# Decoder layer: top-k causal attention, gated experts, ternary Hadamard feed-forward

A Trainium2 kernel in Tile, and a series of changes to it. Each change is traced through the code, then its result is given.

The kernel walks nine token tiles of one or two 128-token blocks, and each tile splits into attention units `(t, c, b)` of eight heads. For each unit TensorE forms scores from a block-diagonal query buffer `qblks`, VectorE picks the top 32 keys with `max` and `match_replace`, ScalarE takes exponentials, and the weights are transposed and applied to `vms`. The generator `attention` yields five times per unit. Between yields the main loop advances the gate sums and, as far as `pace` allows, the expert products and ternary feed-forward of earlier tiles. Long-lived buffers such as `wks` and `exs` are zeroed once and reused, as is `qblks` but for `qblks[0][:, 0]`, which tile 0 writes in full; the working tiles rotate through pool slots, and recorded accesses give the semaphores between engines.

## The inputs

The reference program's inputs, by name, type and shape:

~~~text
x: float32 [16, 128, 256]
ctx_512: float32 [16, 128, 128]
itok_BxS2xS_0_7: int32 [16, 128, 128]
L0_attn_Wq: float32 [256, 256]
L0_attn_bq: float32 [256]
L0_attn_Wk: float32 [256, 256]
L0_attn_bk: float32 [256]
L0_attn_Wv: float32 [256, 256]
L0_attn_bv: float32 [256]
L0_attn_Wo: float32 [256, 256]
L0_attn_bo: float32 [256]
L0_xattn_proj_in: float32 [8, 512, 256]
L0_xattn_proj_out: float32 [8, 256, 512]
L0_ffn_weight: float32 [256, 256]
~~~

## The kernel

This version passes the check below.

~~~python
from contextlib import ExitStack
import concourse.bass as bass
import concourse.tile as tile
from concourse import mybir
from concourse.bass import ts
from concourse.masks import make_identity
from concourse._compat import with_exitstack
F32 = mybir.dt.float32
BF16 = mybir.dt.bfloat16
I32 = mybir.dt.int32
AF = mybir.ActivationFunctionType
ALU = mybir.AluOpType
AX = mybir.AxisListType
P = 128
MASKED = -1e30
TAKEN = -3e38
MAGIC = 12582912.0
def view(ap, offset, dims):
    return bass.AP(ap.tensor, ap.offset + offset, [ap.ap[0], *dims])
@with_exitstack
def decoder_kernel(ctx: ExitStack, tc: tile.TileContext, i: dict, out: bass.AP):
    nc = tc.nc
    NB, S, D = 16, 128, 256
    NH, DH, TOPK = 16, 16, 32
    E, DFF = 8, 512
    SIZES = (1, 1, 2, 2, 2, 2, 2, 2, 2)
    FIRST = [sum(SIZES[:t]) for t in range(len(SIZES))]
    NT = len(SIZES)
    TB = max(SIZES)
    T = TB * S
    DC = D // P
    FC = DFF // P
    HC = NH // DC
    NQ = S // 16
    SCALE = 1.0 / (DH ** 0.5)
    const = ctx.enter_context(tc.tile_pool(name="const", bufs=1))
    wts = ctx.enter_context(tc.tile_pool(name="wts", bufs=1))
    b1 = ctx.enter_context(tc.tile_pool(name="b1", bufs=1))
    b2 = ctx.enter_context(tc.tile_pool(name="b2", bufs=2))
    b3 = ctx.enter_context(tc.tile_pool(name="b3", bufs=3))
    PS = bass.MemoryType.PSUM
    ps = ctx.enter_context(tc.tile_pool(name="ps", bufs=4, space=PS))
    psh = ctx.enter_context(tc.tile_pool(name="psh", bufs=2, space=PS))
    pso = ctx.enter_context(tc.tile_pool(name="pso", bufs=2, space=PS))
    def psum(name, dtype=F32):
        return ps.tile([P, 512], dtype, tag="ps", name=name)
    def load(t, q):
        n, toks = SIZES[t], slice(FIRST[t] * S, (FIRST[t] + SIZES[t]) * S)
        xT = b2.tile([P, DC, T], F32, tag="xT", name=f"xT{t}")
        q.dma_start(xT[:, :, : n * S], i["xT"][:, toks].rearrange("(c p) s -> p c s", p=P))
        x = b3.tile([P, TB, D], F32, tag="x", name=f"x{t}")
        nc.sync.dma_start(x[:, :n], i["x"][toks, :].rearrange("(b p) d -> p b d", p=P))
        return xT, x
    def load_gates(t):
        n, bs = SIZES[t], slice(FIRST[t], FIRST[t] + SIZES[t])
        w = b3.tile([P, TB, S], F32, tag="ctx", name=f"ctx{t}")
        nc.sync.dma_start(w[:, :n], i["ctx_512"][bs].rearrange("b k s -> k b s"))
        k = b3.tile([P, TB, S], I32, tag="tok", name=f"tok{t}")
        nc.sync.dma_start(k[:, :n], i["itok"][bs].rearrange("b k s -> k b s"))
        return w, k
    def weight(name, loads):
        w = wts.tile([P, DC, D], F32, tag=name, name=name)
        src = i[name].rearrange("(c p) o -> p c o", p=P)
        for q, cols in loads:
            q.dma_start(w[:, :, cols], src[:, :, cols])
        return w
    bq = const.tile([P, DC], F32, name="bq")
    bk = const.tile([P, DC], F32, name="bk")
    nc.scalar.dma_start(bq, i["bq"])
    nc.scalar.dma_start(bk, i["bk"])
    wqT = weight("WqT", [(nc.sync, ts(0, P))])
    wkT = weight("WkT", [(nc.scalar, ts(0, P))])
    tc.keep_in_program_order(nc.scalar.preload_act_table_set("natural_log_exp_and_others"))
    loaded = load(0, nc.sync)
    for w, name in ((wqT, "WqT"), (wkT, "WkT")):
        nc.sync.dma_start(w[:, :, ts(1, P)], i[name].rearrange("(c p) o -> p c o", p=P)[:, :, ts(1, P)])
    wvT = weight("WvT", [(nc.sync, slice(0, D))])
    bv = const.tile([P, D], F32, name="bv")
    bo = const.tile([P, D], F32, name="bo")
    nc.scalar.dma_start(bv, i["bv"].partition_broadcast(P))
    nc.scalar.dma_start(bo, i["bo"].partition_broadcast(P))
    next_loaded = load(1, nc.sync)
    woT = weight("WoT", [(nc.sync, slice(0, D))])
    gates0 = load_gates(0)
    hada = wts.tile([P, P], F32, name="hada")
    wf = wts.tile([P, DC, D], F32, tag="Wf", name="Wf")
    w_in = wts.tile([P, E, DC, DFF], F32, name="w_in")
    w_out = wts.tile([P, E, FC, D], F32, name="w_out")
    def load_experts(es):
        for e in es:
            nc.sync.dma_start(w_in[:, e], i["w_in"][e].rearrange("(c p) d -> p c d", p=P))
            nc.sync.dma_start(w_out[:, e], i["w_out"][e].rearrange("(c p) d -> p c d", p=P))
    load_experts(range(0, 3))
    hmask = const.tile([P, HC], F32, name="hmask")
    nc.gpsimd.memset(hmask, 1.0)
    for base, step in ((0, 1), (DH - 1, -1)):
        nc.gpsimd.affine_select(
            out=hmask, in_=hmask, compare_op=ALU.is_ge, fill=0.0, base=base, pattern=[[-DH * step, HC]],
            channel_multiplier=step,
        )
    cm8 = const.tile([P, HC, 16], F32, name="cm8")
    nc.gpsimd.memset(cm8, 0.0)
    nc.gpsimd.affine_select(
        out=cm8, in_=cm8, compare_op=ALU.is_ge, fill=MASKED, base=0, pattern=[[-16, HC], [-1, 16]], channel_multiplier=1
    )
    nc.gpsimd.affine_select(
        out=cm8, in_=cm8, compare_op=ALU.is_ge, fill=0.0, base=0, pattern=[[-16, HC], [0, 16]], channel_multiplier=1
    )
    cmask = const.tile([P, 16], F32, name="cmask")
    nc.vector.tensor_reduce(cmask, cm8.rearrange("p h k -> p k h"), AX.X, ALU.add)
    ident = const.tile([P, P], F32, name="ident")
    make_identity(nc, ident)
    ident16 = const.tile([P, P], BF16, name="ident16")
    nc.gpsimd.tensor_copy(ident16, ident)
    def buffers(shape, n, name):
        return [const.tile(shape, F32, name=f"{name}{k}") for k in range(n)]
    wks = buffers([P, 768], 3, "wk")
    exs = buffers([P, 768], 2, "ex")
    pTs = buffers([P, HC, S], 2, "pT")
    vms = buffers([P, NH, 64], 4, "vm")
    qblks = buffers([P, TB, NQ, HC, 16], 2, "qblk")
    for eng, z in (
        (nc.vector, qblks[1][:, 0]), (nc.vector, wks[0]), (nc.scalar, exs[0]), (nc.gpsimd, vms[0]), (nc.gpsimd, wks[1]), (nc.gpsimd, exs[1]),
        (nc.gpsimd, pTs[0]), (nc.gpsimd, vms[1]), (nc.gpsimd, pTs[1]), (nc.gpsimd, wks[2]),
        (nc.gpsimd, qblks[0][:, 1]), (nc.gpsimd, qblks[1][:, 1]), (nc.gpsimd, vms[2]), (nc.gpsimd, vms[3]),
    ):
        if eng is nc.scalar:
            eng.activation(z, wqT[:, 0, 0:1].to_broadcast(z.shape), AF.Copy, scale=0.0)
        else:
            eng.memset(z, 0.0)
    def room(n):
        return 64 * n if n < 4 else 256 + 128 * (n - 4)
    def keys(n):
        return slice(room(n), room(n) + 16 * (n + 1))
    def layernorm(dst, src, name, eng=nc.gpsimd):
        n = src.shape[1]
        mv = b2.tile([P, TB, 2], F32, tag="mv", name=f"mv_{name}")
        for b in range(n):
            st = b2.tile([P, 6], F32, tag="st", name=f"st_{name}_{b}")
            nc.vector.bn_stats(st, src[:, b])
            nc.vector.bn_aggr(mv[:, b], st)
        var = b2.tile([P, TB], F32, tag="var", name=f"var_{name}")[:, :n]
        eng.tensor_scalar(var, mv[:, :n, 1], 1e-5, None, ALU.add)
        rstd = b2.tile([P, TB], F32, tag="rstd", name=f"rstd_{name}")[:, :n]
        nc.scalar.activation(rstd, var, AF.Ln)
        nc.scalar.activation(rstd, rstd, AF.Exp, scale=-0.5)
        eng.tensor_tensor(var, var, rstd, ALU.mult)
        eng.tensor_tensor(var, var, rstd, ALU.mult)
        eng.tensor_scalar(var, var, -0.5, 1.5, ALU.mult, ALU.add)
        eng.tensor_tensor(rstd, rstd, var, ALU.mult)
        for b in range(n):
            nc.vector.tensor_scalar(
                dst[:, b], src[:, b], mv[:, b, 0:1], rstd[:, b : b + 1], ALU.subtract, ALU.mult
            )
    def queries_keys(t, c, xT):
        n = SIZES[t]
        pp = psum(f"pqk{t}_{c}").rearrange("p (w s) -> p w s", w=2)
        for j, w in enumerate((wqT, wkT)):
            for cc in range(DC):
                nc.tensor.matmul(
                    pp[:, j, : n * S], w[:, cc, ts(c, P)], xT[:, cc, : n * S], start=cc == 0, stop=cc == DC - 1
                )
        kT = b3.tile([P, TB, S], F32, tag="kT", name=f"kT{t}_{c}")
        qblk = qblks[(t * DC + c) % len(qblks)]
        ins = None
        if (t, c) == (0, 0):
            for h in range(HC):
                nc.vector.tensor_scalar(
                    qblk[:, 0, :, h], pp[:, 0, :S].rearrange("p (m q) -> p m q", q=16), bq[:, c : c + 1],
                    hmask[:, h : h + 1], ALU.add, ALU.mult,
                )
        else:
            qT = b2.tile([P, TB, S], F32, tag="qT", name=f"qT{t}_{c}")
            nc.scalar.activation(
                qT[:, :n], pp[:, 0, : n * S].rearrange("p (b s) -> p b s", b=n), AF.Identity, bias=bq[:, c : c + 1]
            )
        nc.scalar.activation(
            kT[:, :n], pp[:, 1, : n * S].rearrange("p (b s) -> p b s", b=n), AF.Identity, bias=bk[:, c : c + 1]
        )
        if (t, c) != (0, 0):
            for h in range(HC):
                ins = nc.sync.dma_start(
                    qblk[ts(h, DH), :n, :, h].rearrange("p b m q -> p (b m) q"),
                    qT[ts(h, DH), :n].rearrange("p b (m q) -> p (b m) q", q=16),
                )
        return qblk, kT, ins
    def values(t, xT, x):
        for b in range(SIZES[t]):
            pv = psum(f"pv{t}_{b}")
            for c in range(DC):
                nc.tensor.matmul(pv[:, :D], xT[:, c, ts(b, S)], wvT[:, c], start=c == 0, stop=c == DC - 1)
            nc.vector.tensor_tensor(
                view(vms[(FIRST[t] + b) % len(vms)], 0, [[256, 4], [80, 4], [1, DH]]),
                pv[:, :D].rearrange("p (g h d) -> p g h d", g=4, h=4),
                bv.rearrange("p (g h d) -> p g h d", g=4, h=4),
                ALU.add,
            )
            nc.gpsimd.tensor_tensor(x[:, b], x[:, b], bo, ALU.add)
    def attn_scores(n, qblk, kT, b):
        hi, lo = psum(f"psh{n}"), psum(f"psl{n}")
        for m in range(NQ):
            dst = hi[:, ts(m - 4, 128)] if m >= 4 else lo[:, ts(m, 64)]
            ins = nc.tensor.matmul(
                dst, qblk[:, b, m].rearrange("p h q -> p (h q)"), kT[:, b, : 128 if m >= 4 else 64], start=True, stop=True
            )
        sc = b2.tile([P, 768], F32, tag="sc", name=f"sc{n}")
        for cols, src, start, step in ((slice(0, 256), lo[:, :256], 0, 80), (slice(256, 768), hi, 320, 144)):
            nc.scalar.copy(sc[:, cols], src)
            d = view(sc, start, [[step, 4], [1, 16]])
            nc.gpsimd.tensor_tensor(d, d, cmask.unsqueeze(1).to_broadcast([P, 4, 16]), ALU.add)
        return sc, ins
    def attn_weights(n, sc):
        wk, ex = wks[n % len(wks)], exs[n % len(exs)]
        m8 = b2.tile([P, NQ, TOPK], F32, tag="m8", name=f"m8{n}")
        nb = b2.tile([P, NQ], F32, tag="nb", name=f"nb{n}")
        z = b2.tile([P, NQ], F32, tag="z", name=f"z{n}")
        for r in range(TOPK // 8):
            left = wk if r else sc
            for m in range(0 if r == 0 else 2, NQ):
                nc.vector.max(m8[:, m, ts(r, 8)], left[:, keys(m)])
            if r == 0:
                nc.vector.tensor_scalar(nb, m8[:, :, 0], -SCALE, None, ALU.mult)
            if r == 1:
                for m in range(NQ):
                    nc.scalar.activation(
                        ex[:, keys(m)], sc[:, keys(m)], AF.Exp, bias=nb[:, m : m + 1], scale=SCALE,
                        accum_out=z[:, m : m + 1] if m < 2 else None,
                    )
            for m in range(2, NQ):
                nc.vector.match_replace(wk[:, keys(m)], m8[:, m, ts(r, 8)], left[:, keys(m)], TAKEN)
            yield
        d8 = b2.tile([P, NQ - 2, TOPK], F32, tag="d8", name=f"d8{n}")
        (nc.gpsimd if n > 3 else nc.vector).tensor_tensor(
            d8, m8[:, 2:], m8[:, 2:, 0:1].to_broadcast([P, NQ - 2, TOPK]), ALU.subtract
        )
        nc.scalar.activation(d8, d8, AF.Exp, scale=SCALE)
        nc.vector.tensor_reduce(z[:, 2:], d8, AX.X, ALU.add)
        rz = b2.tile([P, NQ], F32, tag="rz", name=f"rz{n}")
        nc.vector.reciprocal(rz, z)
        for m in range(2, NQ):
            nc.vector.tensor_scalar(
                wk[:, keys(m)], wk[:, keys(m)], TAKEN, rz[:, m : m + 1], ALU.is_equal, ALU.mult
            )
        eng = nc.gpsimd if n > 1 else nc.vector
        eng.tensor_tensor(
            wk[:, 0:128].rearrange("p (m k) -> p m k", m=2),
            ex[:, 0:128].rearrange("p (m k) -> p m k", m=2),
            rz[:, 0:2].unsqueeze(2).to_broadcast([P, 2, 64]),
            ALU.mult,
        )
        eng.tensor_tensor(wk[:, 128:768], wk[:, 128:768], ex[:, 128:768], ALU.mult)
        yield
    def attn_turn(n):
        p = wks[n % len(wks)]
        hi, lo = psum(f"pth{n}"), psum(f"ptl{n}")
        for m in range(4):
            nc.tensor.transpose(lo[0:64, ts(m, P)], p[:, room(m) : room(m) + 64], ident)
        for m in range(4, NQ):
            nc.tensor.transpose(hi[:, ts(m - 4, P)], p[:, room(m) : room(m) + 128], ident)
        pT = pTs[n % len(pTs)]
        nc.scalar.copy(
            view(pT[0:64], 0, [[16, 4], [S, HC], [1, 16]]),
            lo[0:64].rearrange("p (m h q) -> p m h q", m=4, h=HC),
        )
        nc.scalar.copy(
            view(pT, 64, [[16, 4], [S, HC], [1, 16]]), hi.rearrange("p (m h q) -> p m h q", m=4, h=HC)
        )
    def attn_apply(n, vm, oT, c, b):
        pT = pTs[n % len(pTs)]
        av = psum(f"pav{n}")
        for k in range(4):
            for g in range(2):
                h = 4 * g + k
                nc.tensor.matmul(
                    av[ts(g, 64), :S], vm[:, c * HC + h], pT[:, h], start=k == 0, stop=k == 3
                )
        nc.scalar.copy(oT[:, c, ts(b, S)], av[:, :S])
    def attn_end(t, oT, x):
        n = SIZES[t]
        r = b1.tile([P, TB, D], F32, tag="r", name=f"r1_{t}")
        py = psum(f"py{t}").rearrange("p (b d) -> p b d", b=TB)
        for b in range(n):
            for c in range(DC):
                nc.tensor.matmul(py[:, b], oT[:, c, ts(b, S)], woT[:, c], start=c == 0, stop=c == DC - 1)
        nc.vector.tensor_tensor(r[:, :n], py[:, :n], x[:, :n], ALU.add)
        x1 = b2.tile([P, TB, D], F32, tag="x1", name=f"x1_{t}")
        layernorm(x1[:, :n], r[:, :n], f"a{t}")
        return x1
    def transposed(t, x1):
        n = SIZES[t]
        x1T = b2.tile([P, DC, T], F32, tag="x1T", name=f"x1T{t}")
        pt = psum(f"px1{t}").rearrange("p (c s) -> p c s", c=DC)
        for b in range(n):
            for c in range(DC):
                nc.tensor.transpose(pt[:, c, ts(b, S)], x1[:, b, ts(c, P)], ident)
        nc.scalar.copy(x1T[:, :, : n * S], pt[:, :, : n * S])
        return x1T
    gates = {}
    def token_gates(t):
        n, (w, tok) = SIZES[t], gate_inputs.pop(t)
        tf = b1.tile([P, TB, S], F32, tag="tf", name=f"tf{t}")
        nc.gpsimd.tensor_copy(tf[:, :n], tok[:, :n])
        pg = psum(f"pg{t}").rearrange("p (a b s) -> p a b s", a=2, b=TB)
        for b in range(n):
            nc.tensor.transpose(pg[:, 0, b], w[:, b], ident)
            nc.tensor.transpose(pg[:, 1, b], tf[:, b], ident)
        wt = b1.tile([P, 2, TB, S], F32, tag="wt", name=f"wt{t}")
        nc.scalar.copy(wt[:, :, :n], pg[:, :, :n])
        gates[t] = gate = b2.tile([P, TB, E], F32, tag="gate", name=f"gate{t}")
        yield
        for e in range(E):
            for b in range(n):
                junk = b2.tile([P, S], F32, tag="junk", name=f"junk{t}_{b}_{e}")
                nc.vector.scalar_tensor_tensor(
                    junk, wt[:, 1, b], float(e), wt[:, 0, b], ALU.is_equal, ALU.mult,
                    accum_out=gate[:, b, e : e + 1],
                )
            if e % 2:
                yield
    def experts(t, x1, x1T, acc):
        n = SIZES[t]
        up_cost, down_cost = 0.2 + 0.8 * n, 1.8
        def down(e, hT):
            for b in range(n):
                po = pso.tile([P, 512], F32, tag="po", name=f"po{t}_{e}_{b}")[:, :D]
                for f in range(FC):
                    nc.tensor.matmul(
                        po, hT[:, f, ts(b, S)], w_out[:, e, f], start=f == 0, stop=f == FC - 1
                    )
                nc.vector.scalar_tensor_tensor(
                    acc[:, b], po, gates[t][:, b, e : e + 1], (acc if e else x1)[:, b], ALU.mult, ALU.add
                )
                yield down_cost
        waiting = None
        for e in range(E):
            hT = b2.tile([P, FC, T], F32, tag="hT", name=f"hT{t}_{e}")
            for k in range(FC // 2):
                ph = psh.tile([P, 2, T], F32, tag="ph", name=f"ph{t}_{e}_{k}")
                for f in range(2):
                    for c in range(DC):
                        nc.tensor.matmul(
                            ph[:, f, : n * S], w_in[:, e, c, ts(2 * k + f, P)], x1T[:, c, : n * S],
                            start=c == 0, stop=c == DC - 1,
                        )
                nc.scalar.activation(hT[:, ts(k, 2), : n * S], ph[:, :, : n * S], AF.Relu)
                yield up_cost
            if waiting:
                yield from down(*waiting)
            waiting = (e, hT)
            yield None
        yield from down(*waiting)
    def cost(n):
        return E * (2 * (0.2 + 0.8 * n) + 1.8 * n)
    wfT = wts.tile([P, DC, D], BF16, name="wfT")
    wfs = wts.tile([P, D], F32, name="wfs")
    def ternary():
        nc.sync.dma_start(hada, i["hada"][0:P, 0:P])
        nc.sync.dma_start(wf, i["Wf"].rearrange("(c p) o -> p c o", p=P))
        for c in range(DC):
            s = b2.tile([P, 1], F32, tag="ws", name=f"ws{c}")
            nc.vector.tensor_reduce(s, wf[:, c], AX.X, ALU.add, apply_absolute_value=True)
            nc.vector.tensor_scalar(s, s, 1.0 / D, 1e-5, ALU.mult, ALU.max)
            rs = b2.tile([P, 1], F32, tag="wrs", name=f"wrs{c}")
            nc.vector.reciprocal(rs, s)
            up = b1.tile([P, D], F32, tag="t1", name=f"wup{c}")
            nc.vector.tensor_scalar(up, wf[:, c], rs, 0.5, ALU.mult, ALU.is_gt)
            lo = b1.tile([P, D], F32, tag="t2", name=f"wlo{c}")
            nc.vector.tensor_scalar(lo, wf[:, c], rs, -0.5, ALU.mult, ALU.is_lt)
            tern = b1.tile([P, D], BF16, tag="tern", name=f"tern{c}")
            nc.vector.tensor_tensor(tern, up, lo, ALU.subtract)
            pt = psum(f"pwf{c}", BF16)
            for k in range(DC):
                nc.tensor.transpose(pt[:, ts(k, P)], tern[:, ts(k, P)], ident16)
            nc.scalar.copy(wfT[:, :, ts(c, P)], pt[:, :D].rearrange("p (c s) -> p c s", c=DC))
            pw = psum(f"pws{c}")
            nc.tensor.matmul(pw[:, :P], s.to_broadcast([P, P]), ident, start=True, stop=True)
            nc.scalar.copy(wfs[:, ts(c, P)], pw[:, :P])
    def ffn(t, b0, n, acc, last, tiles):
        tag = f"{t}_{b0}"
        eng = nc.vector if last else nc.gpsimd
        def tmp(name, tg, dtype=F32):
            if name not in tiles:
                tiles[name] = b1.tile([P, TB, D], dtype, tag=tg, name=f"{name}{t}")
            return tiles[name][:, b0 : b0 + n]
        x2 = tmp("x2", "x2")
        layernorm(x2, acc[:, b0 : b0 + n], f"e{tag}", eng)
        sd = tmp("sd", "t1")
        for c, op in enumerate((ALU.add, ALU.subtract)):
            eng.tensor_tensor(sd[:, :, ts(c, P)], x2[:, :, 0:P], x2[:, :, P:D], op)
        yield
        pt = psum(f"psd{tag}").rearrange("p (b d) -> p b d", b=TB)
        for b in range(n):
            for c in range(DC):
                nc.tensor.transpose(pt[:, b, ts(c, P)], sd[:, b, ts(c, P)], ident)
        sdT = tmp("sdT", "t2")
        nc.scalar.copy(sdT, pt[:, :n])
        yield
        px = psum(f"pxh{tag}").rearrange("p (b d) -> p b d", b=TB)
        for b in range(n):
            for c in range(DC):
                nc.tensor.matmul(px[:, b, ts(c, P)], sdT[:, b, ts(c, P)], hada, start=True, stop=True)
        xh = tmp("xh", "xh")
        nc.scalar.copy(xh, px[:, :n])
        yield
        s = b2.tile([P, TB], F32, tag="qs", name=f"qs{tag}")[:, :n]
        nc.vector.tensor_reduce(s, xh, AX.X, ALU.max, apply_absolute_value=True)
        nc.vector.tensor_scalar(s, s, 1e-5, 1.0 / 7.0, ALU.max, ALU.mult)
        rs = b2.tile([P, TB], F32, tag="qrs", name=f"qrs{tag}")[:, :n]
        nc.vector.reciprocal(rs, s)
        q = tmp("q", "t1")
        for b in range(n):
            nc.vector.tensor_scalar(q[:, b], xh[:, b], rs[:, b : b + 1], MAGIC, ALU.mult, ALU.add)
        nc.vector.tensor_scalar(q, q, MAGIC, 7.0, ALU.subtract, ALU.min)
        qi = tmp("qi", "qi", BF16)
        nc.vector.tensor_scalar(qi, q, -8.0, None, ALU.max)
        yield
        pq = psum(f"pq{tag}", BF16).rearrange("p (b d) -> p b d", b=TB)
        for b in range(n):
            for c in range(DC):
                nc.tensor.transpose(pq[:, b, ts(c, P)], qi[:, b, ts(c, P)], ident16)
        qT = tmp("qiT", "qiT", BF16)
        nc.scalar.copy(qT, pq[:, :n])
        yield
        pf = psum(f"pf{tag}").rearrange("p (b d) -> p b d", b=TB)
        y = tmp("y", "t2")
        for b in range(n):
            for c in range(DC):
                nc.tensor.matmul(pf[:, b], qT[:, b, ts(c, P)], wfT[:, c], start=c == 0, stop=c == DC - 1)
            nc.vector.scalar_tensor_tensor(y[:, b], pf[:, b], s[:, b : b + 1], wfs, ALU.mult, ALU.mult)
        eng.tensor_tensor(x2, y, x2, ALU.add)
        layernorm(y, x2, f"f{tag}", eng)
        toks = slice((FIRST[t] + b0) * S, (FIRST[t] + b0 + n) * S)
        nc.sync.dma_start(out[toks, :].rearrange("(b p) d -> p b d", p=P), y)
        yield
    units = [(t, c, b) for t in range(NT) for c in range(DC) for b in range(SIZES[t])]
    inputs, qk, outs, scores = {0: loaded, 1: next_loaded}, {}, {}, {}
    gate_inputs = {0: gates0}
    small, todo = [], []
    projected = []
    def project(u):
        if u >= len(units) or units[u][:2] in projected:
            return
        t, c, _ = units[u]
        projected.append((t, c))
        *qk[t, c], ins = queries_keys(t, c, inputs[t][0])
        if c == 0 and t:
            values(t, *inputs[t])
        if c == 0 and 0 < t < NT - 1:
            inputs[t + 1] = load(t + 1, nc.sync)
        if (t, c) == (1, 1):
            with tc.issue_after(ins.ins):
                load_experts(range(3, E))
        if c == DC - 1 and t < NT - 1:
            gate_inputs[t + 1] = load_gates(t + 1)
    def score(u):
        if u < len(units):
            t, c, b = units[u]
            scores[u], ins = attn_scores(u, *qk[t, c], b)
            if u == 0:
                with tc.issue_after(ins.ins):
                    values(0, *inputs[0])
    FIRST_UNITS = DC * SIZES[0]
    def attention():
        project(0)
        score(0)
        project(1)
        before = [lambda: None, lambda: None]
        for u, (t, c, b) in enumerate(units):
            if (c, b) == (0, 0):
                outs[t] = b2.tile([P, DC, T], F32, tag="oT", name=f"oT{t}")
            if u < FIRST_UNITS:
                project(u + 2)
            if u == 1:
                score(2)
            for k, _ in enumerate(attn_weights(u, scores.pop(u))):
                yield
                if k < len(before):
                    before[k]()
                if k == (2 if u == FIRST_UNITS else 1) and u != 1:
                    project(u + 2)
                    score(u + 1)
            last = c == DC - 1 and b == SIZES[t] - 1
            before = after(u, t, c, b, last)
            if last:
                small.append((t, token_gates(t)))
        for step in before:
            step()
    def after(u, t, c, b, last):
        at = {}
        def products():
            attn_apply(u, vms[(FIRST[t] + b) % len(vms)], outs[t], c, b)
        def end():
            at["x1"] = attn_end(t, outs[t], inputs[t][1])
        def turn():
            todo.append((t, at["x1"], transposed(t, at["x1"])))
        steps = [lambda: attn_turn(u), products]
        if last and t == 0:
            return [steps[0], lambda: (products(), end()), lambda: None, turn]
        return steps + [end, lambda: None, turn] if last else steps
    def rest():
        ready = None
        for t in range(NT):
            while not todo:
                yield None
            _, x1, x1T = todo.pop(0)
            while small and small[0][0] <= t:
                for _ in small.pop(0)[1]:
                    pass
            acc = b2.tile([P, TB, D], F32, tag="acc", name=f"acc{t}")
            for c in experts(t, x1, x1T, acc):
                if c is None:
                    if ready:
                        next(ready, None)
                else:
                    yield c
            if t < NT - 1:
                ready = ffn(t, 0, SIZES[t], acc, False, {})
        tiles = {}
        ends = [ffn(t, b, 1, acc, True, tiles) for b in range(SIZES[t])]
        while ends:
            for f in list(ends):
                if next(f, 0) == 0:
                    ends.remove(f)
        yield 0.0
    def pace(k):
        k -= steps_of[0]
        got = 0.0
        for t in range(1, NT):
            part = min(max(k, 0), steps_of[t])
            got += cost(SIZES[t - 1]) * part / steps_of[t]
            k -= steps_of[t]
        return got
    work = rest()
    LAG = 6
    done = 0.0
    steps_of = [5 * DC * n for n in SIZES]
    count = 0
    for _ in attention():
        count += 1
        if small and next(small[0][1], 0) == 0:
            small.pop(0)
        while done < pace(count - LAG):
            c = next(work)
            if c is None:
                break
            done += c
        if count == 20:
            ternary()
    for _ in work:
        pass
def kernel(**inputs):
    import numpy as np
    import concourse.bacc as bacc
    from concourse.bass_utils import run_bass_kernel_spmd
    a = {k: np.asarray(v) for k, v in inputs.items()}
    D, P_ = 256, 128
    x = a["x"].reshape(-1, D)
    h = np.array([[1.0]])
    while h.shape[0] < D:
        h = np.block([[h, h], [h, -h]])
    laid = {
        "x": x,
        "xT": x.T,
        "ctx_512": a["ctx_512"],
        "itok": a["itok_BxS2xS_0_7"],
        "WqT": a["L0_attn_Wq"].T,
        "WkT": a["L0_attn_Wk"].T,
        "WvT": a["L0_attn_Wv"].T,
        "WoT": a["L0_attn_Wo"].T,
        "bq": a["L0_attn_bq"].reshape(2, P_).T,
        "bk": a["L0_attn_bk"].reshape(2, P_).T,
        "bv": a["L0_attn_bv"],
        "bo": a["L0_attn_bo"],
        "w_in": a["L0_xattn_proj_in"].transpose(0, 2, 1),
        "w_out": a["L0_xattn_proj_out"].transpose(0, 2, 1),
        "Wf": a["L0_ffn_weight"],
        "hada": (h / np.sqrt(D)).astype(np.float32),
    }
    nc = bacc.Bacc("TRN2", target_bir_lowering=False, num_devices=1)
    arrays, args = {}, {}
    for name, v in laid.items():
        v = np.ascontiguousarray(v)
        arrays[f"in_{name}"] = v
        args[name] = nc.dram_tensor(f"in_{name}", v.shape, mybir.dt.from_np(v.dtype), kind="ExternalInput").ap()
    out = nc.dram_tensor("out_y", x.shape, F32, kind="ExternalOutput").ap()
    with tile.TileContext(nc) as tc:
        decoder_kernel(tc, args, out)
    r = run_bass_kernel_spmd(nc, [arrays], core_ids=[0])
    return r.results[0]["out_y"].reshape(a["x"].shape)
~~~

## The check

Each version is built for the chip and then run in the instruction-level simulator with its race detector on. The run must end, and the outputs must be finite and agree with the reference within bounds. A version can fail by a data race (a PSUM bank conflict among them), a semaphore race, a deadlock, NaN or inf, wrong values, a read of memory that it has not written, or a refusal by the build. The simulator fills memory that was never written with NaN and refuses most reads of bytes that still belong to an earlier tile. Tile gives a tile its slot at its first write; tiles of one tag take their slots in the order in which the code first writes them, while other ready work may be reordered; a deadlock over slots is found when the kernel is built.

## Change 1, to the kernel above

~~~diff
--- before.py
+++ after.py
@@ -120,7 +120,7 @@
     vms = buffers([P, NH, 64], 4, "vm")
     qblks = buffers([P, TB, NQ, HC, 16], 2, "qblk")
     for eng, z in (
-        (nc.vector, qblks[1][:, 0]), (nc.vector, wks[0]), (nc.scalar, exs[0]), (nc.gpsimd, vms[0]), (nc.gpsimd, wks[1]), (nc.gpsimd, exs[1]),
+        (nc.vector, wks[0]), (nc.scalar, exs[0]), (nc.gpsimd, vms[0]), (nc.gpsimd, wks[1]), (nc.gpsimd, exs[1]),
         (nc.gpsimd, pTs[0]), (nc.gpsimd, vms[1]), (nc.gpsimd, pTs[1]), (nc.gpsimd, wks[2]),
         (nc.gpsimd, qblks[0][:, 1]), (nc.gpsimd, qblks[1][:, 1]), (nc.gpsimd, vms[2]), (nc.gpsimd, vms[3]),
     ):
@@ -220,7 +220,6 @@
                 nc.vector.max(m8[:, m, ts(r, 8)], left[:, keys(m)])
             if r == 0:
                 nc.vector.tensor_scalar(nb, m8[:, :, 0], -SCALE, None, ALU.mult)
-            if r == 1:
                 for m in range(NQ):
                     nc.scalar.activation(
                         ex[:, keys(m)], sc[:, keys(m)], AF.Exp, bias=nb[:, m : m + 1], scale=SCALE,
@@ -459,7 +458,6 @@
             if u == 0:
                 with tc.issue_after(ins.ins):
                     values(0, *inputs[0])
-    FIRST_UNITS = DC * SIZES[0]
     def attention():
         project(0)
         score(0)
@@ -468,17 +466,16 @@
         for u, (t, c, b) in enumerate(units):
             if (c, b) == (0, 0):
                 outs[t] = b2.tile([P, DC, T], F32, tag="oT", name=f"oT{t}")
-            if u < FIRST_UNITS:
+            if u < DC * SIZES[0]:
                 project(u + 2)
             if u == 1:
                 score(2)
+            else:
+                before.insert(2, lambda: (project(u + 2), score(u + 1)))
             for k, _ in enumerate(attn_weights(u, scores.pop(u))):
                 yield
                 if k < len(before):
                     before[k]()
-                if k == (2 if u == FIRST_UNITS else 1) and u != 1:
-                    project(u + 2)
-                    score(u + 1)
             last = c == DC - 1 and b == SIZES[t] - 1
             before = after(u, t, c, b, last)
             if last:
@@ -494,9 +491,7 @@
         def turn():
             todo.append((t, at["x1"], transposed(t, at["x1"])))
         steps = [lambda: attn_turn(u), products]
-        if last and t == 0:
-            return [steps[0], lambda: (products(), end()), lambda: None, turn]
-        return steps + [end, lambda: None, turn] if last else steps
+        return steps + [end, turn] if last else steps
     def rest():
         ready = None
         for t in range(NT):
@@ -531,7 +526,6 @@
             k -= steps_of[t]
         return got
     work = rest()
-    LAG = 6
     done = 0.0
     steps_of = [5 * DC * n for n in SIZES]
     count = 0
@@ -539,7 +533,7 @@
         count += 1
         if small and next(small[0][1], 0) == 0:
             small.pop(0)
-        while done < pace(count - LAG):
+        while done < pace(count - 4):
             c = next(work)
             if c is None:
                 break
~~~

The change drops the start-up memset of qblks[1][:, 0], moves the Exp activations of attn_weights into its first round, and reschedules the project, score, end, turn and expert steps. Two things are to be checked: whether every element of qblks[1][:, 0] that attn_scores reads has been written by then, and whether the lambda inserted in before fills scores[u + 1] ahead of its pop.

`project(1)` runs `queries_keys` for `(t, c)` = (0, 1), which takes `qblks[1]`. The test `(t, c) == (0, 0)` is false, so block 0 is filled by eight transfers to `qblk[ts(h, DH), :n, :, h]` with `n` = 1. Each covers the 16 partitions of its own head column: for one `m` the eight write 8 * 16 * 16 = 2048 of 128 * 128 elements. The start-up list now zeroes `qblks[0][:, 1]` and `qblks[1][:, 1]`, both block 1. The matmul in `attn_scores` takes `qblk[:, b, m]` on all 128 partitions, so for `b` = 0 it needs 14336 elements per `m` that were never written.

The lambda enters at index 2. `attn_weights` yields five times, so it runs at `k` = 2 of the iteration whose `u` it reads, and `score(u + 1)` stores before the next pop; at `u` = 1 `score(2)` is called directly. That place holds. At `u` = 0 the lambda calls `score(1)` on `qk[0, 1]`, which issues the first read of the unwritten part of `qblks[1]`.

Verdict: it reads memory that it has not written, or goes out of bounds.

Result: the version read memory that it had not written, or went out of bounds.

~~~text
RuntimeError: Attempt to read data for sbuf tensor qblk1_151 (id: 41) accessed memory that's partially uninitialized
~~~

## Change 2, to the kernel above

~~~diff
--- before.py
+++ after.py
@@ -220,7 +220,6 @@
                 nc.vector.max(m8[:, m, ts(r, 8)], left[:, keys(m)])
             if r == 0:
                 nc.vector.tensor_scalar(nb, m8[:, :, 0], -SCALE, None, ALU.mult)
-            if r == 1:
                 for m in range(NQ):
                     nc.scalar.activation(
                         ex[:, keys(m)], sc[:, keys(m)], AF.Exp, bias=nb[:, m : m + 1], scale=SCALE,
@@ -459,7 +458,6 @@
             if u == 0:
                 with tc.issue_after(ins.ins):
                     values(0, *inputs[0])
-    FIRST_UNITS = DC * SIZES[0]
     def attention():
         project(0)
         score(0)
@@ -468,17 +466,16 @@
         for u, (t, c, b) in enumerate(units):
             if (c, b) == (0, 0):
                 outs[t] = b2.tile([P, DC, T], F32, tag="oT", name=f"oT{t}")
-            if u < FIRST_UNITS:
+            if u < DC * SIZES[0]:
                 project(u + 2)
             if u == 1:
                 score(2)
+            else:
+                before.insert(2, lambda: (project(u + 2), score(u + 1)))
             for k, _ in enumerate(attn_weights(u, scores.pop(u))):
                 yield
                 if k < len(before):
                     before[k]()
-                if k == (2 if u == FIRST_UNITS else 1) and u != 1:
-                    project(u + 2)
-                    score(u + 1)
             last = c == DC - 1 and b == SIZES[t] - 1
             before = after(u, t, c, b, last)
             if last:
@@ -494,9 +491,7 @@
         def turn():
             todo.append((t, at["x1"], transposed(t, at["x1"])))
         steps = [lambda: attn_turn(u), products]
-        if last and t == 0:
-            return [steps[0], lambda: (products(), end()), lambda: None, turn]
-        return steps + [end, lambda: None, turn] if last else steps
+        return steps + [end, turn] if last else steps
     def rest():
         ready = None
         for t in range(NT):
@@ -531,7 +526,6 @@
             k -= steps_of[t]
         return got
     work = rest()
-    LAG = 6
     done = 0.0
     steps_of = [5 * DC * n for n in SIZES]
     count = 0
@@ -539,7 +533,7 @@
         count += 1
         if small and next(small[0][1], 0) == 0:
             small.pop(0)
-        while done < pace(count - LAG):
+        while done < pace(count - 4):
             c = next(work)
             if c is None:
                 break
~~~

The change issues the Exp activations of attn_weights in its first round, puts project and score into the before list, gives all tiles one list of closing steps, and paces experts by count - 4. Two things are to be checked: whether the inserted lambda fills scores[u + 1] ahead of its pop, and whether each gate, x1 and acc slot's last reader is written before the slot's next tile.

`attn_weights` yields four times in its `r` loop and once at the end, so `k` runs 0 to 4. `after` returns two entries, or four for a tile's last unit; the insertion makes three or five, and each gets a `k`. The lambda runs in the iteration whose `u` it reads, so `score(u + 1)` stores before the next pop; at `u` = 1 `score(2)` is called directly.

Let S(t) be the step count when tile t's attention ends. `pace(count - 4)` has all of `experts(t)` written by S(t+1) + 4. Gate t+2 is first written at S(t+2) + 2, 18 steps later, and `x1` of t+2 by `end` after step S(t+2) + 4; the last tile's gate and `x1` are written in the closing loops, after S(8). `acc` of t is last read by the first `next(ready)` inside `experts(t + 1)`, ahead of `experts(t + 2)`. Two slots suffice for each.

At `u` = 2, `load(3)` stands one step before `attn_end(0)`, the last reader of `x0`. That reader needs tile 0's `oT` and `x`, `woT` and a slot of `ps`. The `ps` tiles written between the load and that reader are those of `score(3)`, which read `qblks[1]` and the `kT` that `project(3)` made and nothing that `load(3)` brings, so the load waits without a circle.

Verdict: it passes the check.

Result: the version passed the check.

## Change 3, on top of change 2

~~~diff
--- before.py
+++ after.py
@@ -427,7 +427,7 @@
                 nc.tensor.matmul(pf[:, b], qT[:, b, ts(c, P)], wfT[:, c], start=c == 0, stop=c == DC - 1)
             nc.vector.scalar_tensor_tensor(y[:, b], pf[:, b], s[:, b : b + 1], wfs, ALU.mult, ALU.mult)
         eng.tensor_tensor(x2, y, x2, ALU.add)
-        layernorm(y, x2, f"f{tag}", eng)
+        layernorm(y, x2, f"f{tag}")
         toks = slice((FIRST[t] + b0) * S, (FIRST[t] + b0 + n) * S)
         nc.sync.dma_start(out[toks, :].rearrange("(b p) d -> p b d", p=P), y)
         yield
@@ -442,7 +442,7 @@
         t, c, _ = units[u]
         projected.append((t, c))
         *qk[t, c], ins = queries_keys(t, c, inputs[t][0])
-        if c == 0 and t:
+        if c == 0:
             values(t, *inputs[t])
         if c == 0 and 0 < t < NT - 1:
             inputs[t + 1] = load(t + 1, nc.sync)
~~~

The change lets the second layernorm of ffn use its default engine, and lets project call values at c == 0 for every tile, tile 0 included. Two things are to be checked: whether the operands that nc.gpsimd takes in that layernorm are in SBUF and ordered with the other engines' steps, and whether bo is added to each x[:, b] exactly once.

In `layernorm` the lines on `eng` work on `mv`, `var` and `rstd`, tiles of pool `b2` in SBUF. `nc.vector.bn_aggr` writes `mv` and `nc.scalar.activation` writes `rstd`; these are recorded accesses to the same tiles, so the engines wait on each other. Only the last tile changes engine, since `ffn` gives every other tile `nc.gpsimd` already. This place holds.

`attention` calls `project(0)`, where `if c == 0:` now admits `t` = 0 and runs `values(0, *inputs[0])`. Next it calls `score(0)`, where `if u == 0:` runs `values(0, *inputs[0])` again; `tc.issue_after(ins.ins)` adds an order and removes no work. Writing `vms[0]` twice is harmless, because each write starts from `pv` and `bv`. The line `nc.gpsimd.tensor_tensor(x[:, b], x[:, b], bo, ALU.add)` reads its own result, so `x[:, 0]` ends as x + 2 * bo.

`attn_end(0)` adds that to `py`. Its `layernorm` removes a mean and a scale per token, not a vector over 256 channels, so the 128 tokens of batch 0 come out wrong.

Verdict: it gives wrong values.

Result: the version gave wrong values.

~~~text
output 0 (16, 128, 256): relative error 2.653e-02 (under 2e-2 is asked for); farthest at (0, 104, 183): 0.4503263831138611 for -0.029959987848997116
~~~

## Change 4, on top of change 2

~~~diff
--- before.py
+++ after.py
@@ -320,14 +320,14 @@
         n = SIZES[t]
         up_cost, down_cost = 0.2 + 0.8 * n, 1.8
         def down(e, hT):
+            po = pso.tile([P, TB, D], F32, tag="po", name=f"po{t}_{e}")
             for b in range(n):
-                po = pso.tile([P, 512], F32, tag="po", name=f"po{t}_{e}_{b}")[:, :D]
                 for f in range(FC):
                     nc.tensor.matmul(
-                        po, hT[:, f, ts(b, S)], w_out[:, e, f], start=f == 0, stop=f == FC - 1
+                        po[:, b], hT[:, f, ts(b, S)], w_out[:, e, f], start=f == 0, stop=f == FC - 1
                     )
                 nc.vector.scalar_tensor_tensor(
-                    acc[:, b], po, gates[t][:, b, e : e + 1], (acc if e else x1)[:, b], ALU.mult, ALU.add
+                    acc[:, b], po[:, b], gates[t][:, b, e : e + 1], (acc if e else x1)[:, b], ALU.mult, ALU.add
                 )
                 yield down_cost
         waiting = None
@@ -382,7 +382,7 @@
                 tiles[name] = b1.tile([P, TB, D], dtype, tag=tg, name=f"{name}{t}")
             return tiles[name][:, b0 : b0 + n]
         x2 = tmp("x2", "x2")
-        layernorm(x2, acc[:, b0 : b0 + n], f"e{tag}", eng)
+        layernorm(x2, acc[:, b0 : b0 + n], f"e{tag}")
         sd = tmp("sd", "t1")
         for c, op in enumerate((ALU.add, ALU.subtract)):
             eng.tensor_tensor(sd[:, :, ts(c, P)], x2[:, :, 0:P], x2[:, :, P:D], op)
~~~

The change gives both blocks of an expert's down product one po tile of pso, and lets the first layernorm of ffn use its default engine. Two things are to be checked: whether po[:, 0] keeps its finished sums until they are read although po[:, 1] opens its own group in that bank, and whether nc.gpsimd's operands in layernorm are in SBUF.

`po` is `[P, TB, D]` in F32: 2 * 256 * 4 = 2048 bytes per partition, one bank. The loop over `b` writes all four matmuls of `po[:, 0]`, then the VectorE read of it, then the group of `po[:, 1]`. The Trainium skill, on its page "PSUM — Partial Sum Buffer", states that a starting matmul clears the written-bits of the whole bank but not the data, and that matmul writes land in issue order. The first group has added its last term by then, so its sums stay. TensorE and VectorE accesses to one bank of one tile are serialised by the dependency tracking. All reads of a `po` also stand before the tile two experts later takes that one of the two `pso` slots.

In `layernorm` the lines on `eng` take `mv[:, :n, 1]`, `var` and `rstd`, all from `b2` in SBUF. `acc` is read by `nc.vector.bn_stats`, and `dst` is written by `nc.vector.tensor_scalar`. Only the last tile moves to `nc.gpsimd`, and recorded accesses order those small tiles between the engines.

Verdict: it passes the check.

Result: the version passed the check.

## Change 5, on top of change 4

~~~diff
--- before.py
+++ after.py
@@ -120,7 +120,7 @@
     vms = buffers([P, NH, 64], 4, "vm")
     qblks = buffers([P, TB, NQ, HC, 16], 2, "qblk")
     for eng, z in (
-        (nc.vector, qblks[1][:, 0]), (nc.vector, wks[0]), (nc.scalar, exs[0]), (nc.gpsimd, vms[0]), (nc.gpsimd, wks[1]), (nc.gpsimd, exs[1]),
+        (nc.vector, wks[0]), (nc.scalar, exs[0]), (nc.gpsimd, vms[0]), (nc.gpsimd, wks[1]), (nc.gpsimd, exs[1]),
         (nc.gpsimd, pTs[0]), (nc.gpsimd, vms[1]), (nc.gpsimd, pTs[1]), (nc.gpsimd, wks[2]),
         (nc.gpsimd, qblks[0][:, 1]), (nc.gpsimd, qblks[1][:, 1]), (nc.gpsimd, vms[2]), (nc.gpsimd, vms[3]),
     ):
@@ -132,7 +132,7 @@
         return 64 * n if n < 4 else 256 + 128 * (n - 4)
     def keys(n):
         return slice(room(n), room(n) + 16 * (n + 1))
-    def layernorm(dst, src, name, eng=nc.gpsimd):
+    def layernorm(dst, src, name):
         n = src.shape[1]
         mv = b2.tile([P, TB, 2], F32, tag="mv", name=f"mv_{name}")
         for b in range(n):
@@ -140,14 +140,14 @@
             nc.vector.bn_stats(st, src[:, b])
             nc.vector.bn_aggr(mv[:, b], st)
         var = b2.tile([P, TB], F32, tag="var", name=f"var_{name}")[:, :n]
-        eng.tensor_scalar(var, mv[:, :n, 1], 1e-5, None, ALU.add)
+        nc.gpsimd.tensor_scalar(var, mv[:, :n, 1], 1e-5, None, ALU.add)
         rstd = b2.tile([P, TB], F32, tag="rstd", name=f"rstd_{name}")[:, :n]
         nc.scalar.activation(rstd, var, AF.Ln)
         nc.scalar.activation(rstd, rstd, AF.Exp, scale=-0.5)
-        eng.tensor_tensor(var, var, rstd, ALU.mult)
-        eng.tensor_tensor(var, var, rstd, ALU.mult)
-        eng.tensor_scalar(var, var, -0.5, 1.5, ALU.mult, ALU.add)
-        eng.tensor_tensor(rstd, rstd, var, ALU.mult)
+        nc.gpsimd.tensor_tensor(var, var, rstd, ALU.mult)
+        nc.gpsimd.tensor_tensor(var, var, rstd, ALU.mult)
+        nc.gpsimd.tensor_scalar(var, var, -0.5, 1.5, ALU.mult, ALU.add)
+        nc.gpsimd.tensor_tensor(rstd, rstd, var, ALU.mult)
         for b in range(n):
             nc.vector.tensor_scalar(
                 dst[:, b], src[:, b], mv[:, b, 0:1], rstd[:, b : b + 1], ALU.subtract, ALU.mult
@@ -163,7 +163,7 @@
         kT = b3.tile([P, TB, S], F32, tag="kT", name=f"kT{t}_{c}")
         qblk = qblks[(t * DC + c) % len(qblks)]
         ins = None
-        if (t, c) == (0, 0):
+        if t == 0:
             for h in range(HC):
                 nc.vector.tensor_scalar(
                     qblk[:, 0, :, h], pp[:, 0, :S].rearrange("p (m q) -> p m q", q=16), bq[:, c : c + 1],
@@ -177,7 +177,7 @@
         nc.scalar.activation(
             kT[:, :n], pp[:, 1, : n * S].rearrange("p (b s) -> p b s", b=n), AF.Identity, bias=bk[:, c : c + 1]
         )
-        if (t, c) != (0, 0):
+        if t:
             for h in range(HC):
                 ins = nc.sync.dma_start(
                     qblk[ts(h, DH), :n, :, h].rearrange("p b m q -> p (b m) q"),
@@ -200,7 +200,7 @@
         hi, lo = psum(f"psh{n}"), psum(f"psl{n}")
         for m in range(NQ):
             dst = hi[:, ts(m - 4, 128)] if m >= 4 else lo[:, ts(m, 64)]
-            ins = nc.tensor.matmul(
+            nc.tensor.matmul(
                 dst, qblk[:, b, m].rearrange("p h q -> p (h q)"), kT[:, b, : 128 if m >= 4 else 64], start=True, stop=True
             )
         sc = b2.tile([P, 768], F32, tag="sc", name=f"sc{n}")
@@ -208,7 +208,7 @@
             nc.scalar.copy(sc[:, cols], src)
             d = view(sc, start, [[step, 4], [1, 16]])
             nc.gpsimd.tensor_tensor(d, d, cmask.unsqueeze(1).to_broadcast([P, 4, 16]), ALU.add)
-        return sc, ins
+        return sc
     def attn_weights(n, sc):
         wk, ex = wks[n % len(wks)], exs[n % len(exs)]
         m8 = b2.tile([P, NQ, TOPK], F32, tag="m8", name=f"m8{n}")
@@ -240,16 +240,15 @@
             nc.vector.tensor_scalar(
                 wk[:, keys(m)], wk[:, keys(m)], TAKEN, rz[:, m : m + 1], ALU.is_equal, ALU.mult
             )
-        eng = nc.gpsimd if n > 1 else nc.vector
-        eng.tensor_tensor(
+        nc.gpsimd.tensor_tensor(
             wk[:, 0:128].rearrange("p (m k) -> p m k", m=2),
             ex[:, 0:128].rearrange("p (m k) -> p m k", m=2),
             rz[:, 0:2].unsqueeze(2).to_broadcast([P, 2, 64]),
             ALU.mult,
         )
-        eng.tensor_tensor(wk[:, 128:768], wk[:, 128:768], ex[:, 128:768], ALU.mult)
-        yield
-    def attn_turn(n):
+        nc.gpsimd.tensor_tensor(wk[:, 128:768], wk[:, 128:768], ex[:, 128:768], ALU.mult)
+        yield
+    def attn_apply(n, vm, oT, c, b):
         p = wks[n % len(wks)]
         hi, lo = psum(f"pth{n}"), psum(f"ptl{n}")
         for m in range(4):
@@ -264,8 +263,6 @@
         nc.scalar.copy(
             view(pT, 64, [[16, 4], [S, HC], [1, 16]]), hi.rearrange("p (m h q) -> p m h q", m=4, h=HC)
         )
-    def attn_apply(n, vm, oT, c, b):
-        pT = pTs[n % len(pTs)]
         av = psum(f"pav{n}")
         for k in range(4):
             for g in range(2):
@@ -427,7 +424,7 @@
                 nc.tensor.matmul(pf[:, b], qT[:, b, ts(c, P)], wfT[:, c], start=c == 0, stop=c == DC - 1)
             nc.vector.scalar_tensor_tensor(y[:, b], pf[:, b], s[:, b : b + 1], wfs, ALU.mult, ALU.mult)
         eng.tensor_tensor(x2, y, x2, ALU.add)
-        layernorm(y, x2, f"f{tag}", eng)
+        layernorm(y, x2, f"f{tag}")
         toks = slice((FIRST[t] + b0) * S, (FIRST[t] + b0 + n) * S)
         nc.sync.dma_start(out[toks, :].rearrange("(b p) d -> p b d", p=P), y)
         yield
@@ -442,7 +439,7 @@
         t, c, _ = units[u]
         projected.append((t, c))
         *qk[t, c], ins = queries_keys(t, c, inputs[t][0])
-        if c == 0 and t:
+        if c == 0:
             values(t, *inputs[t])
         if c == 0 and 0 < t < NT - 1:
             inputs[t + 1] = load(t + 1, nc.sync)
@@ -454,10 +451,7 @@
     def score(u):
         if u < len(units):
             t, c, b = units[u]
-            scores[u], ins = attn_scores(u, *qk[t, c], b)
-            if u == 0:
-                with tc.issue_after(ins.ins):
-                    values(0, *inputs[0])
+            scores[u] = attn_scores(u, *qk[t, c], b)
     def attention():
         project(0)
         score(0)
@@ -490,8 +484,7 @@
             at["x1"] = attn_end(t, outs[t], inputs[t][1])
         def turn():
             todo.append((t, at["x1"], transposed(t, at["x1"])))
-        steps = [lambda: attn_turn(u), products]
-        return steps + [end, turn] if last else steps
+        return [products, end, turn] if last else [products, lambda: None]
     def rest():
         ready = None
         for t in range(NT):
~~~

The change fixes layernorm's small arithmetic on nc.gpsimd without an eng parameter, drops the memset of qblks[1][:, 0], builds tile 0's queries on VectorE, merges attn_turn into attn_apply, and moves values(0) into project. Two things are to be checked: whether every remaining call of layernorm fits its new signature, and whether all of qblks[1][:, 0] is written before attn_scores reads it.

The calls are `layernorm(x1[:, :n], r[:, :n], f"a{t}")` in `attn_end`, and `layernorm(x2, acc[:, b0 : b0 + n], f"e{tag}")` and `layernorm(y, x2, f"f{tag}")` in `ffn`. Each passes three arguments to `def layernorm(dst, src, name):`. The five lines inside that used `eng` name `nc.gpsimd` and work on `mv`, `var` and `rstd`, tiles of `b2` in SBUF. `ffn` still binds its own `eng` for its `sd` and `x2` lines, so every name resolves.

`project(1)` meets `if t == 0:` and takes `qblks[1]`. Its loop writes `qblk[:, 0, :, h]` for `h` 0 to 7 on all 128 partitions, 8 * 8 * 16 = 1024 elements each, which is all of block 0, with zeros from `hmask` off the diagonal. `score(1)` reads it later, at `k` = 2 of `u` = 0.

The merged `attn_apply` runs at `k` = 0, `end` at 1, the inserted lambda at 2 and `turn` at 3, so `oT` precedes `end` and `at["x1"]` precedes `turn`. `values(0)` is called once, from `project(0)`, so `bo` is added once.

Verdict: it passes the check.

Result: the version passed the check.
